# A change to a kernel

A Trainium2 kernel in Tile for eight cores. Each change is traced through the code before it is run; then its result is given, and at the end why.

## The inputs

From the reference program:

~~~python
kernel_name = 'mk_sandwich_d1_jaxref_r2_a9e720'
_drawn_inputs = setup_float32
def setup_float32(seed: int=0):
    np.random.seed(seed)
    _w = jnp.asarray
    def _L0_attn_setup():
        import jax, jax.numpy as jnp
        import numpy as np
        H = 16
        W = 128
        NEG = -1000000000.0
        key = jax.random.key(0)
        k1, k2 = jax.random.split(key)
        x = jax.random.normal(k1, (4, 2048, 512), dtype=jnp.float32)
        w_qkv = jax.random.normal(k2, (512, 1536), dtype=jnp.float32) * 0.02
        return {'x': x, 'w_qkv': w_qkv}
    _L0_attn_in = _L0_attn_setup()
    def _L0_ffn_setup():
        import jax, jax.numpy as jnp
        import numpy as np
        B, S, H, F, E = (8, 1024, 512, 2048, 8)
        INIT_LAMBDA = 0.2
        key = jax.random.key(0)
        ks = jax.random.split(key, 12)
        std = 0.02
        return {'hidden_states': jax.random.normal(ks[0], (B, S, H), jnp.float32), 'gate_w1': jax.random.normal(ks[1], (H, H), jnp.float32) * 0.01, 'gate_b1': jnp.zeros((H,), jnp.float32), 'gate_w2': jax.random.normal(ks[2], (E, H), jnp.float32) * 0.01, 'gate_b2': jnp.full((E,), INIT_LAMBDA, jnp.float32), 'W1': jax.random.normal(ks[3], (F, H), jnp.float32) * std, 'b1': jax.random.normal(ks[4], (F,), jnp.float32) * std, 'W2': jax.random.normal(ks[5], (H, F), jnp.float32) * std, 'b2': jax.random.normal(ks[6], (H,), jnp.float32) * std, 'TW1': jax.random.normal(ks[7], (E, F, H), jnp.float32) * std, 'Tb1': jax.random.normal(ks[8], (E, F), jnp.float32) * std, 'TW2': jax.random.normal(ks[9], (E, H, F), jnp.float32) * std, 'Tb2': jax.random.normal(ks[10], (E, H), jnp.float32) * std}
    _L0_ffn_in = _L0_ffn_setup()
    _d = {'L0_attn_x': _L0_attn_in['x'], 'L0_attn_w_qkv': _L0_attn_in['w_qkv'], 'L0_ffn_gate_w1': _L0_ffn_in['gate_w1'], 'L0_ffn_gate_b1': _L0_ffn_in['gate_b1'], 'L0_ffn_gate_w2': _L0_ffn_in['gate_w2'], 'L0_ffn_gate_b2': _L0_ffn_in['gate_b2'], 'L0_ffn_W1': _L0_ffn_in['W1'], 'L0_ffn_b1': _L0_ffn_in['b1'], 'L0_ffn_W2': _L0_ffn_in['W2'], 'L0_ffn_b2': _L0_ffn_in['b2'], 'L0_ffn_TW1': _L0_ffn_in['TW1'], 'L0_ffn_Tb1': _L0_ffn_in['Tb1'], 'L0_ffn_TW2': _L0_ffn_in['TW2'], 'L0_ffn_Tb2': _L0_ffn_in['Tb2']}
    _x0 = _d['L0_attn_x']
    _d['L0_attn_x'] = jax.random.normal(jax.random.fold_in(jax.random.key(0), 1), (4, 2048, 512), dtype=_x0.dtype)
    del _x0
    return _d
def setup_float32(seed=0):
    import zlib
    import numpy as np
    out = dict(_drawn_inputs(seed))
    spreads = {'L0_ffn_gate_b1': (0.0, 0.737), 'L0_ffn_gate_b2': (0.20000000298023224, 0.2)}
    factors = {'L0_ffn_gate_w1': 3.548, 'L0_ffn_Tb1': 4.153, 'L0_ffn_Tb2': 2.72}
    for name, (base, spread) in spreads.items():
        noise = np.random.default_rng([zlib.crc32(name.encode()), seed]).standard_normal(out[name].shape)
        drawn = base * np.exp(spread * noise) if base else spread * noise
        out[name] = jnp.asarray(drawn.astype(out[name].dtype))
    for name, factor in factors.items():
        out[name] = (out[name] * factor).astype(out[name].dtype)
    return out
def setup_inputs():
    return {k: jnp.asarray(v).astype(jnp.bfloat16) for k, v in setup_float32(0).items()}
~~~

## The kernel

This version passes the check below.

~~~python
from concourse import bass, mybir
from concourse.masks import make_identity
import concourse.tile as tile
BF = mybir.dt.bfloat16
F32 = mybir.dt.float32
ACT = mybir.ActivationFunctionType
ALU = mybir.AluOpType
AX = mybir.AxisListType
from concourse.libnrt import PhysicalAddress, get_dma_mask_from_physical, logical_to_physical_core_id
EPS = 1e-5
def phys_core(arm, rank):
    return logical_to_physical_core_id(arm.logical - arm.logical % 8 + rank, arm.node_id_4 & 1, trn_type="TRN2")
def input_shard_spec():
    c8 = ("core_a", "core_b", "hbm")
    return {
        "L0_attn_x": (("core_a", "core_b"), None, None),
        "L0_ffn_W1": (c8, None),
        "L0_ffn_W2": (None, c8),
        "L0_ffn_TW1": (None, c8, None),
        "L0_ffn_TW2": (None, None, c8),
    }
def kernel(tc, ins, outs):
    nc = tc.nc
    out = outs[0]
    x = ins["L0_attn_x"]
    P = 128
    SC = 32 ** -0.5
    ET = mybir.EngineType
    PE, AC, DV, PL = ET.PE, ET.Activation, ET.DVE, ET.Pool
    from contextlib import ExitStack
    with ExitStack() as es:
        pp = es.enter_context(tc.tile_pool(name="persist", bufs=1))
        big = es.enter_context(tc.tile_pool(name="big", bufs=2))
        psS = es.enter_context(tc.tile_pool(name="psS", bufs=2, space=bass.MemoryType.PSUM))
        psM = es.enter_context(tc.tile_pool(name="psM", bufs=2, space=bass.MemoryType.PSUM))
        psV = es.enter_context(tc.tile_pool(name="psV", bufs=2, space=bass.MemoryType.PSUM))
        sm = es.enter_context(tc.tile_pool(name="small", bufs=6))
        wk = es.enter_context(tc.tile_pool(name="work", bufs=2))
        W1r = pp.tile([P, 2, 8, 4, 128], BF, name="W1r")
        W2r = pp.tile([P, 2, 8, 512], BF, name="W2r")
        wq = W1r[:].rearrange("p a r k f -> p (a r k f)")[:, 0:6144].rearrange("p (k n) -> p k n", k=4)
        gw1n = W2r[:, 0, 0:4, :]
        pid = nc.sync.partition_id()
        half = pid % 2
        x1 = pp.tile([P, 9, 512], BF, name="x1")
        wv = ins["L0_attn_w_qkv"][:, :].rearrange("(k p) n -> p k n", p=P)
        for k in range(2):
            nc.scalar.dma_start(out=wq[:, k, 0:1024], in_=wv[:, k, 0:1024])
        for j in range(9):
            off = (half * (15 - 2 * j) + j) * 128
            nc.sync.dma_start(out=x1[:, j], in_=x[0, bass.ds(off, 128), :])
            if j == 2:
                for k in range(2, 4):
                    nc.sync.dma_start(out=wq[:, k, 0:1024], in_=wv[:, k, 0:1024])
            if j == 5:
                nc.sync.dma_start(out=wq[:, :, 1024:1536], in_=wv[:, :, 1024:1536])
        nc.sync.dma_start(out=gw1n, in_=ins["L0_ffn_gate_w1"][:, :].rearrange("(k p) n -> p k n", p=P))
        w2n = pp.tile([8, 512], BF, name="w2n")
        nc.sync.dma_start(out=w2n[:], in_=ins["L0_ffn_gate_w2"][:, :])
        b2c = pp.tile([8, 1], BF, name="b2c")
        nc.sync.dma_start(out=b2c[:], in_=ins["L0_ffn_gate_b2"][:].rearrange("(p o) -> p o", o=1))
        bn = pp.tile([4, 128], BF, name="bn")
        nc.sync.dma_start(out=bn[:], in_=ins["L0_ffn_gate_b1"][:].rearrange("(a b) -> a b", b=128))
        tb1 = pp.tile([9, 2048], BF, name="tb1")
        nc.sync.dma_start(out=tb1[0:8], in_=ins["L0_ffn_Tb1"][:, :])
        nc.sync.dma_start(out=tb1[8:9], in_=ins["L0_ffn_b1"][:].rearrange("(a b) -> a b", a=1))
        tb2 = pp.tile([9, 512], BF, name="tb2")
        nc.sync.dma_start(out=tb2[0:8], in_=ins["L0_ffn_Tb2"][:, :])
        nc.sync.dma_start(out=tb2[8:9], in_=ins["L0_ffn_b2"][:].rearrange("(a b) -> a b", a=1))
        tw1 = big.tile([P, 16, 512], BF, tag="big", name="tw1")
        tw2 = big.tile([P, 32, 256], BF, tag="big", name="tw2")
        w1n = pp.tile([P, 2, 512], BF, name="w1n")
        w2m = pp.tile([P, 4, 256], BF, name="w2m")
        nc.sync.dma_start(out=w1n[:], in_=ins["L0_ffn_W1"][:, :].rearrange("(k p) n -> p k n", p=P))
        nc.sync.dma_start(out=w2m[:], in_=ins["L0_ffn_W2"][:, :].rearrange("(k p) n -> p k n", p=P))
        for e in range(8):
            nc.sync.dma_start(out=tw1[16 * e:16 * e + 16], in_=ins["L0_ffn_TW1"][e].rearrange("(g f) h -> f g h", f=16))
        for e in range(8):
            nc.sync.dma_start(out=tw2[16 * e:16 * e + 16], in_=ins["L0_ffn_TW2"][e].rearrange("(g h) f -> h g f", h=16))
        ident = pp.tile([P, P], BF, name="ident")
        make_identity(nc, ident[:])
        nhalf = pp.tile([P, 1], F32, name="nhalf")
        nc.gpsimd.memset(nhalf[:], -0.5)
        gmask = pp.tile([P, 16], F32, name="gmask")
        ex8 = pp.tile([8, 8, 16], BF, name="ex8")
        gw1T = pp.tile([P, 4, 512], BF, name="gw1T")
        w2rep = pp.tile([P, 4, P], BF, name="w2rep")
        gb1 = pp.tile([P, 4], F32, name="gb1")
        gb1n = pp.tile([P, 4], F32, name="gb1n")
        xh2T = pp.tile([P, 4, 1024], BF, name="xh2T")
        hp = pp.tile([P, 4, 5], F32, name="hp")
        hs = pp.tile([P, 4], BF, name="hs")
        hsf = pp.tile([P, 4], F32, name="hsf")
        hsall = pp.tile([P, 8, 4], BF, name="hsall")
        ri = pp.tile([P, 8, 16], F32, name="ri")
        idr = ident[:].unsqueeze(1).broadcast_to([P, 4, 128])
        def mm_tile(shape, dt):
            return psM.tile(shape, dt, tag="mm", name="mm")
        def prep_T(k):
            pt = mm_tile([P, 512], BF)
            for o in range(4):
                nc.tensor.transpose(pt[:, o * 128:(o + 1) * 128], gw1n[:, o, k * 128:(k + 1) * 128], ident[:])
            nc.vector.tensor_copy(out=gw1T[:, k], in_=pt[:])
        def prep_misc():
            nc.vector.tensor_reduce(out=gmask[:], in_=ident[:].rearrange("p (e f) -> p f e", f=16), axis=AX.X, op=ALU.add)
            nc.vector.tensor_copy(out=ex8[:], in_=ident[0:8, 0:8].unsqueeze(2).broadcast_to([8, 8, 16]))
            e8 = ex8[:].rearrange("p a b -> p (a b)")
            pw = mm_tile([P, 4, 128], F32)
            for ob in range(4):
                nc.tensor.matmul(pw[:, ob], w2n[:, ob * 128:(ob + 1) * 128], e8, start=True, stop=True)
            nc.vector.tensor_scalar_mul(out=w2rep[:], in0=pw[:], scalar1=1.0 / 2048)
            pb = mm_tile([P, 4], BF)
            nc.tensor.transpose(pb[:], bn[:], ident[0:4, 0:4])
            nc.vector.tensor_copy(out=gb1[:], in_=pb[:])
            nc.vector.tensor_scalar_mul(out=gb1n[:], in0=gb1[:], scalar1=-1.0)
            nc.gpsimd.memset(hp[:, 0:2, 4:5], 0.0)
            nc.vector.tensor_scalar_mul(out=hp[:, 2:4, 4:5], in0=gb1[:, 2:4].unsqueeze(2), scalar1=128.0)
        def ln_stats(src):
            st = sm.tile([P, 6], F32, tag="bnst", name="bnst")
            nc.vector.bn_stats(out=st[:], in_=src)
            ag = sm.tile([P, 2], F32, tag="bnag", name="bnag")
            nc.vector.bn_aggr(out=ag[:], in_=st[:])
            ve = sm.tile([P, 1], F32, tag="ve", name="ve")
            nc.vector.tensor_scalar_add(out=ve[:], in0=ag[:, 1:2], scalar1=EPS)
            rs = sm.tile([P, 1], F32, tag="rs", name="rs")
            nc.gpsimd.tensor_tensor(out=rs[:], in0=ve[:], in1=nhalf[:, 0:1], op=ALU.pow)
            return ag[:, 0:1], rs[:]
        def ln_apply(dst, src, m, rs):
            nc.vector.tensor_scalar(out=dst, in0=src, scalar1=m, scalar2=rs, op0=ALU.subtract, op1=ALU.mult)
        with tc.tile_pool(name="attn", bufs=1) as pa, tc.manual_schedule(engines={PE, AC, DV, PL}):
            QT = pa.tile([P, 4, 1024], BF, name="QT")
            KT = pa.tile([P, 4, 1152], BF, name="KT")
            V = pa.tile([P, 9, 16, 33], BF, name="V")
            nc.gpsimd.memset(V[:, :, :, 32:33], 1.0)
            xT = [pa.tile([P, 4, 384], BF, name=f"xT{c}") for c in range(3)]
            xh = {}
            blk = {}
            dmy = sm.tile([1, 8], F32, tag="dmy", name="dmy")
            st1 = {}
            def As(w):
                st1[w] = ln_stats(x1[:, w])
            def Ap(w):
                xh[w] = wk.tile([P, 512], BF, tag="xh", bufs=4, name="xh")
                ln_apply(xh[w][:], x1[:, w], *st1[w])
            def T(w):
                c, i = divmod(w, 3)
                pt = mm_tile([P, 4, 128], BF)
                for k in range(4):
                    nc.tensor.transpose(pt[:, k], xh[w][:, k * 128:(k + 1) * 128], ident[:])
                (nc.scalar.copy if c == 0 else nc.vector.tensor_copy)(out=xT[c][:, :, i * 128:(i + 1) * 128], in_=pt[:])
            def QK(c, g, which):
                dst, col = ((QT, 0), (KT, 512))[which]
                n = 384 if (c < 2 or which) else 256
                ps = mm_tile([P, 512], F32)
                for k in range(4):
                    nc.tensor.matmul(ps[:, :n], wq[:, k, col + g * 128:col + (g + 1) * 128], xT[c][:, k, :n], start=(k == 0), stop=(k == 3))
                e = nc.scalar.copy if (c == 0 and which) else nc.vector.tensor_copy
                e(out=dst[:, g, c * 384:c * 384 + n], in_=ps[:, :n])
            def VV(w):
                c, i = divmod(w, 3)
                ps = mm_tile([P, 512], F32)
                for k in range(4):
                    nc.tensor.matmul(ps[:], xT[c][:, k, i * 128:(i + 1) * 128], wq[:, k, 1024:1536], start=(k == 0), stop=(k == 3))
                nc.scalar.copy(out=V[:, w, :, 0:32], in_=ps[:].rearrange("p (h e) -> p h e", e=32))
            def s_tiles():
                t = [psS.tile([P, 1024], F32, tag="sc", name="sc") for _ in range(2)]
                return t, [pa.tile([P, 1024], BF, tag="PT", bufs=22, name="PT") for _ in range(2)]
            def s_exp(ps, pt):
                for a, b in zip(ps, pt):
                    nc.scalar.activation(out=b[:], in_=a[:], func=ACT.Exp, scale=SC)
            def D1(w, gp):
                q0 = max(w - 1, 0)
                ps, pt = s_tiles()
                for gg in range(2):
                    for r in range(4):
                        g, o = gp * 2 + gg, (r % 2) * 512 + gg * 256
                        nc.tensor.matmul(ps[r // 2][:, o:o + 256], KT[r * 32:r * 32 + 32, g, w * 128:(w + 1) * 128], QT[r * 32:r * 32 + 32, g, q0 * 128:q0 * 128 + 256], start=True, stop=True)
                        for q in range(2):
                            blk[(w, q0 + q, g * 4 + r)] = pt[r // 2][:, o + q * 128:o + (q + 1) * 128]
                s_exp(ps, pt)
            def D2(w, n):
                ps, pt = s_tiles()
                for g in range(4):
                    for r in range(4):
                        o = (r % 2) * 512 + g * 128
                        nc.tensor.matmul(ps[r // 2][:, o:o + 128], KT[r * 32:r * 32 + 32, g, w * 128:(w + 1) * 128], QT[r * 32:r * 32 + 32, g, n * 128:(n + 1) * 128], start=True, stop=True)
                        blk[(w, n, g * 4 + r)] = pt[r // 2][:, o:o + 128]
                s_exp(ps, pt)
            att = {}
            xh2 = {}
            def PV(n, hf):
                ks = [w for w in (n - 1, n, n + 1) if w >= 0]
                if hf == 0:
                    att[n] = wk.tile([P, 512], BF, tag="att", bufs=3, name="att")
                ps = psV.tile([P, 8, 33], F32, tag="pv", name="pv")
                for hh in range(8):
                    h = hf * 8 + hh
                    for w in ks:
                        nc.tensor.matmul(ps[:, hh], blk[(w, n, h)], V[:, w, h], start=(w == ks[0]), stop=(w == ks[-1]))
                r = ri[:, n, hf * 8:hf * 8 + 8]
                nc.vector.reciprocal(out=r, in_=ps[:, :, 32])
                nc.vector.tensor_tensor(out=att[n][:, hf * 256:(hf + 1) * 256].rearrange("p (h e) -> p h e", e=32), in0=ps[:, :, 0:32], in1=r.unsqueeze(2).broadcast_to([P, 8, 32]), op=ALU.mult)
            st2 = {}
            def L1(n):
                st2[n] = ln_stats(att[n][:])
            def L2(n):
                y = wk.tile([P, 512], BF, tag="y", name="y")
                ln_apply(y[:], att[n][:], *st2[n])
                nc.vector.tensor_tensor(out=x1[:, n], in0=x1[:, n], in1=y[:], op=ALU.add)
                st2[n] = ln_stats(x1[:, n])
            def L3(n):
                xh2[n] = wk.tile([P, 512], BF, tag="xh2", name="xh2")
                ln_apply(xh2[n][:], x1[:, n], *st2[n])
            def T3(n):
                pt = mm_tile([P, 4, 128], BF)
                for k in range(4):
                    nc.tensor.transpose(pt[:, k], xh2[n][:, k * 128:(k + 1) * 128], ident[:])
                nc.vector.tensor_copy(out=xh2T[:, :, n * 128:(n + 1) * 128], in_=pt[:])
            def G(c, o):
                t0, n = ((0, 384), (384, 384), (768, 128), (896, 128))[c]
                ps = psS.tile([P, 384], F32, tag="sc", name="gps") if o % 2 and (c, o) != (0, 1) else mm_tile([P, 384], F32)
                for k in range(4):
                    nc.tensor.matmul(ps[:, :n], gw1T[:, k, o * 128:(o + 1) * 128], xh2T[:, k, t0:t0 + n], start=(k == 0), stop=(k == 3))
                gj = wk.tile([P, 384], BF, tag="gj", name="gj")
                if c == 3 and o >= 2:
                    nc.vector.tensor_scalar(out=gj[:, :n], in0=ps[:, :n], scalar1=gb1n[:, o:o + 1], scalar2=0.0, op0=ALU.max, op1=ALU.add, accum_out=hp[:, o, c:c + 1])
                else:
                    nc.scalar.activation(out=gj[:, :n], in_=ps[:, :n], func=ACT.Relu, bias=gb1[:, o:o + 1], accum_out=hp[:, o, c:c + 1])
            def DG(w):
                nc.scalar.activation(out=dmy[:], in_=gb1[0:1, 0:1].broadcast_to([1, 8]), func=ACT.Gelu_apprx_tanh)
            env = dict(As=As, Ap=Ap, L1=L1, L2=L2, L3=L3, DG=DG, T=T, QK=QK, VV=VV, D1=D1, D2=D2, PV=PV, T3=T3, G=G, PT_=prep_T, PM=prep_misc)
            def run(text):
                for tok in text.split():
                    name, *a = tok.split(":")
                    if name == "QKb":
                        c, g = map(int, a)
                        QK(c, g, 0)
                        QK(c, g, 1)
                    else:
                        env[name](*map(int, a))
            run("""
            As:0 As:1 Ap:0 T:0 As:2 Ap:1 T:1 Ap:2 T:2 QKb:0:0 QKb:0:1 As:3
            D1:0:0 As:4 QKb:0:2 Ap:3 QKb:0:3
            D1:0:1 Ap:4 T:3 VV:0 As:5 T:4
            D1:1:0 VV:1 Ap:5 T:5 QK:1:0:0 As:6
            D1:1:1 VV:2 Ap:6 QK:1:1:0 As:7
            D2:1:2 QK:1:2:0 QK:1:3:0 PV:0:0 Ap:7
            D1:2:0 PV:0:1 As:8 QK:1:0:1 L1:0
            D1:2:1 QK:1:1:1 Ap:8 QK:1:2:1 L2:0
            D2:2:3 QK:1:3:1 PV:1:0 PV:1:1 L3:0
            D1:3:0 L1:1 VV:3 T:6 T:7
            D1:3:1 L2:1 T3:0 VV:4 T:8
            D2:3:4 L3:1 PV:2:0 PV:2:1 PM
            D1:4:0 L1:2 QK:2:0:0 QK:2:1:0 VV:5
            D1:4:1 L2:2 T3:1 QK:2:2:0 QK:2:3:0 QK:2:0:1
            D2:4:5 L3:2 PV:3:0 PV:3:1 PT_:0
            D1:5:0 L1:3 QK:2:1:1 QK:2:2:1 T3:2 PT_:1
            D1:5:1 L2:3 QK:2:3:1 VV:6
            D2:5:6 L3:3 PV:4:0 PV:4:1
            D1:6:0 L1:4 VV:7 T3:3 PT_:2
            D1:6:1 L2:4 VV:8 PT_:3
            D2:6:7 L3:4 PV:5:0 PV:5:1
            D2:8:7 L1:5 T3:4 G:0:0 G:0:1
            D1:7:0 L2:5 PV:6:0 PV:7:0
            D1:7:1 L3:5 T3:5 PV:6:1 L1:6 PV:7:1 L1:7 DG:0
            L2:6 G:0:2 G:0:3 L2:7 G:1:0 L3:6 G:1:1 G:1:2 T3:6 G:1:3 L3:7 G:2:0 G:2:1
            G:2:2 G:2:3 T3:7 G:3:0 G:3:2 G:3:1 G:3:3
            """)
            nc.vector.tensor_reduce(out=hsf[:], in_=hp[:], axis=AX.X, op=ALU.add)
            nc.vector.tensor_copy(out=hs[:], in_=hsf[:])
        with tc.tile_pool(name="ffn", bufs=1) as pf:
            with tc.collective(replica_groups=[list(range(8))], shared_outs=[hsall[:], W1r[:], W2r[:]], sems=5) as cc:
                s = cc.sems
                inc = cc.remote_dma_broadcast_einops(hsall[:], hs[:], remote_sem=s[0], repeat="R p f -> S p R f")
                cc.wait_inc(s[0], inc, acquire=[hsall[:]])
                def m_tile(wt, fb, u):
                    if fb == 0:
                        ps = psS.tile([P, 2, 4, 128], F32, tag="sc", name="mg")
                        hbs = [(u * 2 + i, ps[:, i]) for i in range(2)]
                    elif u == 0:
                        hbs = [(i, psV.tile([P, 4, 128], F32, tag="pv", name="mg")[:]) for i in range(2)]
                    else:
                        hbs = [(2 + i, psM.tile([P, 4, 128], F32, tag="mm", name="mg")[:]) for i in range(2)]
                    for hb, ps in hbs:
                        lhs = w1n[:, fb, hb * 128:(hb + 1) * 128] if wt == 0 else w2m[:, hb, fb * 128:(fb + 1) * 128]
                        nc.tensor.matmul(ps, lhs, idr, start=True, stop=False)
                    return hbs
                def m_add(wt, fb, hbs, S):
                    for hb, ps in hbs:
                        for q in range(8):
                            lhs = tw1[:, fb * 8 + q, hb * 128:(hb + 1) * 128] if wt == 0 else tw2[:, hb * 8 + q, fb * 128:(fb + 1) * 128]
                            nc.tensor.matmul(ps[:, :, q * 16:(q + 1) * 16], lhs, G[:], start=False, stop=(q == 7))
                        (nc.vector.tensor_copy if hb == 1 else nc.scalar.copy)(out=S[:, :, 0, hb], in_=ps)
                        nc.vector.tensor_copy(out=S[:, :, 1, hb], in_=S[:, :, 0, hb])
                def m_send(wt, fb, S):
                    dst = (W1r[:, fb].rearrange("p r k f -> p r (k f)"), W2r[:, fb])[wt]
                    sem = s[1 + wt * 2 + fb]
                    inc = cc.remote_dma_broadcast_einops(dst, S[:].rearrange("p b t k f -> p (b t) (k f)"), remote_sem=sem, rearrange="R P S F -> S P R F")
                    cc.wait_inc(sem, inc, acquire=[dst])
                with tc.manual_schedule(engines={PE, AC, DV}):
                    t00 = [m_tile(0, 0, u) for u in range(2)]
                    t01 = [m_tile(0, 1, 0)]
                    pg = psM.tile([P, 4], F32, tag="mm", name="pg")
                    nc.tensor.matmul(pg[:], ex8[:].rearrange("p a b -> p (a b)"), b2c[:].broadcast_to([8, 4]), start=True, stop=False)
                    hv = hsall[:].rearrange("p (b t) o -> p t o b", t=2)
                    for t in range(2):
                        for ob in range(4):
                            nc.tensor.matmul(pg[:], w2rep[:, ob], hv[:, t, ob], start=False, stop=(t == 1 and ob == 3))
                    G = pp.tile([P, 4, 16], BF, name="G")
                    nc.vector.tensor_tensor(out=G[:], in0=gmask[:].unsqueeze(1).broadcast_to([P, 4, 16]), in1=pg[:].unsqueeze(2).broadcast_to([P, 4, 16]), op=ALU.mult)
                    go = pp.tile([9, P], BF, name="go")
                    nc.gpsimd.memset(go[:], 1.0)
                    vb = nc.vector.partition_id() // 2
                    S00 = pf.tile([P, 4, 2, 4, 128], BF, tag="S", bufs=2, name="S")
                    for hbs in t00:
                        m_add(0, 0, hbs, S00)
                    m_send(0, 0, S00)
                    t01.append(m_tile(0, 1, 1))
                    S01 = pf.tile([P, 4, 2, 4, 128], BF, tag="S", bufs=2, name="S")
                    for hbs in t01:
                        m_add(0, 1, hbs, S01)
                    m_send(0, 1, S01)
                    t10 = [m_tile(1, 0, u) for u in range(2)]
                    S10 = pf.tile([P, 4, 2, 4, 128], BF, tag="S", bufs=2, name="S")
                    for hbs in t10:
                        m_add(1, 0, hbs, S10)
                    m_send(1, 0, S10)
                    pg8 = psM.tile([8, 4], F32, tag="mm", name="pg8")
                    nc.tensor.matmul(pg8[:], ident[0:8, 0:8], b2c[:].broadcast_to([8, 4]), start=True, stop=False)
                    for t in range(2):
                        for ob in range(4):
                            nc.tensor.matmul(pg8[:], w2rep[:, ob].rearrange("p (e f) -> p f e", f=16)[:, 0], hv[:, t, ob], start=False, stop=(t == 1 and ob == 3))
                    g8 = pp.tile([8, 4], F32, name="g8")
                    nc.vector.tensor_copy(out=g8[:], in_=pg8[:])
                    nc.vector.tensor_copy(out=go[0:8, :], in_=g8[:, bass.ds(vb, 1)].broadcast_to([8, P]))
                    pmb = psM.tile([P, 16], F32, tag="mm", name="pmb")
                    for fb in range(16):
                        nc.tensor.matmul(pmb[:, fb:fb + 1], tb1[:, fb * 128:(fb + 1) * 128], go[:, 0:1], start=True, stop=True)
                    mb1 = pp.tile([P, 16], F32, name="mb1")
                    nc.vector.tensor_copy(out=mb1[:], in_=pmb[:])
                    t11 = [m_tile(1, 1, u) for u in range(2)]
                    S11 = pf.tile([P, 4, 2, 4, 128], BF, tag="S", bufs=2, name="S")
                    for hbs in t11:
                        m_add(1, 1, hbs, S11)
                    m_send(1, 1, S11)
            stage = pf.tile([P, 8, 8, 512], BF, name="stage")
            with tc.collective(replica_groups=[list(range(8))], shared_outs=[stage[:]], sems=8) as cc, tc.manual_schedule(engines={PE}):
                s = cc.sems
                uT = [big.tile([P, 16, 512], BF, tag="big", name="uT") for _ in range(2)]
                n1 = 0
                for fb in range(2):
                    for c in range(2):
                        for R in range(8):
                            if n1 % 2 == 0:
                                ps = psS.tile([P, 512], F32, tag="sc", name="u")
                            else:
                                ps = psM.tile([P, 512], F32, tag="mm", name="u")
                            n1 += 1
                            for k in range(4):
                                nc.tensor.matmul(ps[:], W1r[:, fb, R, k], xh2T[:, k, c * 512:(c + 1) * 512], start=(k == 0), stop=(k == 3))
                            nc.scalar.activation(out=uT[c][:, fb * 8 + R], in_=ps[:], func=ACT.Gelu_apprx_tanh, bias=mb1[:, R * 2 + fb:R * 2 + fb + 1])
                for j in range(8):
                    c, t = divmod(j, 4)
                    ps = psV.tile([P, 512], F32, tag="pv", name="o")
                    nc.tensor.matmul(ps[:], go[:], tb2[:], start=True, stop=False)
                    for fb in range(2):
                        for R in range(8):
                            nc.tensor.matmul(ps[:], uT[c][:, fb * 8 + R, t * 128:(t + 1) * 128], W2r[:, fb, R], start=False, stop=(fb == 1 and R == 7))
                    m, rs = ln_stats(ps[:])
                    y = wk.tile([P, 512], BF, tag="y", name="y")
                    ln_apply(y[:], ps[:], m, rs)
                    ot = stage[:, j, 0]
                    nc.vector.tensor_tensor(out=ot, in0=x1[:, j], in1=y[:], op=ALU.add)
                    for arm in tc.SwitchCoreId([mybir.EngineType.Pool, mybir.EngineType.SP], n=256):
                        rank = arm.logical % 8
                        src = phys_core(arm, rank)
                        dst = phys_core(arm, 0)
                        pa = PhysicalAddress.from_phys(dst)
                        if rank:
                            cc.remote_dma(stage[:, j, rank], ot, remote_sem=s[j], pid=pa.pnc, routing_id=pa.rid, dma_engine_mask=get_dma_mask_from_physical(src, dst))
                        else:
                            if j == 0:
                                cc.wait_entry_barrier(synchronizes=[])
                            n = sum(bin(get_dma_mask_from_physical(phys_core(arm, r), dst)).count("1") for r in range(1, 8))
                            cc.wait_inc(s[j], n, acquire=[stage[:, j]])
                            for t2 in range(2):
                                jj = 15 - j if t2 else j
                                nc.sync.dma_start(out=out[:, jj * 128:(jj + 1) * 128, :].rearrange("b p f -> p b f"), in_=stage[:, j].rearrange("p (b t) f -> p t b f", t=2)[:, t2])
~~~

## The check

Each version is built for the chip and then run in the instruction-level simulator with its race detector on. The run must end, and the outputs must be finite and agree with the reference within bounds. A version can fail by a data race, a semaphore race, a deadlock, NaN or inf, wrong values, a read of memory that it has not written, or a refusal by the build. The simulator fills memory that was never written with NaN and refuses most reads of bytes that still belong to an earlier tile. Tile gives a tile its slot at its first write; tiles of one tag take their slots in the order in which the code first writes them, while other ready work may be reordered; a deadlock over slots is found when the kernel is built.

## Change 1, to the kernel above

~~~diff
--- before.py
+++ after.py
@@ -31,15 +31,15 @@
     with ExitStack() as es:
         pp = es.enter_context(tc.tile_pool(name="persist", bufs=1))
         big = es.enter_context(tc.tile_pool(name="big", bufs=2))
-        psS = es.enter_context(tc.tile_pool(name="psS", bufs=2, space=bass.MemoryType.PSUM))
-        psM = es.enter_context(tc.tile_pool(name="psM", bufs=2, space=bass.MemoryType.PSUM))
-        psV = es.enter_context(tc.tile_pool(name="psV", bufs=2, space=bass.MemoryType.PSUM))
         sm = es.enter_context(tc.tile_pool(name="small", bufs=6))
         wk = es.enter_context(tc.tile_pool(name="work", bufs=2))
         W1r = pp.tile([P, 2, 8, 4, 128], BF, name="W1r")
         W2r = pp.tile([P, 2, 8, 512], BF, name="W2r")
         wq = W1r[:].rearrange("p a r k f -> p (a r k f)")[:, 0:6144].rearrange("p (k n) -> p k n", k=4)
         gw1n = W2r[:, 0, 0:4, :]
+        pst = ExitStack()
+        psS = pst.enter_context(tc.tile_pool(name="psS", bufs=2, space=bass.MemoryType.PSUM))
+        psM = pst.enter_context(tc.tile_pool(name="psM", bufs=4, space=bass.MemoryType.PSUM))
         pid = nc.sync.partition_id()
         half = pid % 2
         x1 = pp.tile([P, 9, 512], BF, name="x1")
@@ -88,7 +88,7 @@
         gb1 = pp.tile([P, 4], F32, name="gb1")
         gb1n = pp.tile([P, 4], F32, name="gb1n")
         xh2T = pp.tile([P, 4, 1024], BF, name="xh2T")
-        hp = pp.tile([P, 4, 5], F32, name="hp")
+        hp = pp.tile([P, 4, 6], F32, name="hp")
         hs = pp.tile([P, 4], BF, name="hs")
         hsf = pp.tile([P, 4], F32, name="hsf")
         hsall = pp.tile([P, 8, 4], BF, name="hsall")
@@ -118,15 +118,20 @@
         def ln_stats(src):
             st = sm.tile([P, 6], F32, tag="bnst", name="bnst")
             nc.vector.bn_stats(out=st[:], in_=src)
+            return ln_rest(st[:])
+        def ln_rest(st):
             ag = sm.tile([P, 2], F32, tag="bnag", name="bnag")
-            nc.vector.bn_aggr(out=ag[:], in_=st[:])
+            nc.vector.bn_aggr(out=ag[:], in_=st)
             ve = sm.tile([P, 1], F32, tag="ve", name="ve")
             nc.vector.tensor_scalar_add(out=ve[:], in0=ag[:, 1:2], scalar1=EPS)
             rs = sm.tile([P, 1], F32, tag="rs", name="rs")
             nc.gpsimd.tensor_tensor(out=rs[:], in0=ve[:], in1=nhalf[:, 0:1], op=ALU.pow)
             return ag[:, 0:1], rs[:]
-        def ln_apply(dst, src, m, rs):
-            nc.vector.tensor_scalar(out=dst, in0=src, scalar1=m, scalar2=rs, op0=ALU.subtract, op1=ALU.mult)
+        def ln_apply(dst, src, m, rs, eng=nc.vector):
+            eng.tensor_scalar(out=dst, in0=src, scalar1=m, scalar2=rs, op0=ALU.subtract, op1=ALU.mult)
+        warm = mm_tile([P, 4, 128], F32)
+        for _ in range(12):
+            nc.tensor.matmul(warm[:], ident[:], idr, start=True, stop=True)
         with tc.tile_pool(name="attn", bufs=1) as pa, tc.manual_schedule(engines={PE, AC, DV, PL}):
             QT = pa.tile([P, 4, 1024], BF, name="QT")
             KT = pa.tile([P, 4, 1152], BF, name="KT")
@@ -141,7 +146,7 @@
                 st1[w] = ln_stats(x1[:, w])
             def Ap(w):
                 xh[w] = wk.tile([P, 512], BF, tag="xh", bufs=4, name="xh")
-                ln_apply(xh[w][:], x1[:, w], *st1[w])
+                ln_apply(xh[w][:], x1[:, w], *st1[w], eng=nc.gpsimd if w >= 6 else nc.vector)
             def T(w):
                 c, i = divmod(w, 3)
                 pt = mm_tile([P, 4, 128], BF)
@@ -192,7 +197,7 @@
                 ks = [w for w in (n - 1, n, n + 1) if w >= 0]
                 if hf == 0:
                     att[n] = wk.tile([P, 512], BF, tag="att", bufs=3, name="att")
-                ps = psV.tile([P, 8, 33], F32, tag="pv", name="pv")
+                ps = mm_tile([P, 8, 33], F32)
                 for hh in range(8):
                     h = hf * 8 + hh
                     for w in ks:
@@ -203,10 +208,20 @@
             st2 = {}
             def L1(n):
                 st2[n] = ln_stats(att[n][:])
+            half_st = {}
+            def LH(n, hf):
+                if hf == 0:
+                    half_st[n] = sm.tile([P, 2, 6], F32, tag="bnst2", name="bnst2")
+                nc.vector.bn_stats(out=half_st[n][:, hf], in_=att[n][:, hf * 256:(hf + 1) * 256])
+                if hf == 1:
+                    st2[n] = ln_rest(half_st[n][:])
             def L2(n):
                 y = wk.tile([P, 512], BF, tag="y", name="y")
                 ln_apply(y[:], att[n][:], *st2[n])
-                nc.vector.tensor_tensor(out=x1[:, n], in0=x1[:, n], in1=y[:], op=ALU.add)
+                (nc.gpsimd if n < 5 else nc.vector).tensor_tensor(out=x1[:, n], in0=x1[:, n], in1=y[:], op=ALU.add)
+                if n >= 5:
+                    st2[n] = ln_stats(x1[:, n])
+            def LS(n):
                 st2[n] = ln_stats(x1[:, n])
             def L3(n):
                 xh2[n] = wk.tile([P, 512], BF, tag="xh2", name="xh2")
@@ -215,20 +230,28 @@
                 pt = mm_tile([P, 4, 128], BF)
                 for k in range(4):
                     nc.tensor.transpose(pt[:, k], xh2[n][:, k * 128:(k + 1) * 128], ident[:])
-                nc.vector.tensor_copy(out=xh2T[:, :, n * 128:(n + 1) * 128], in_=pt[:])
+                if n < 7:
+                    nc.vector.tensor_copy(out=xh2T[:, :, n * 128:(n + 1) * 128], in_=pt[:])
+                else:
+                    nc.vector.tensor_copy(out=xh2T[:, 0:2, n * 128:(n + 1) * 128], in_=pt[:, 0:2])
+                    nc.scalar.copy(out=xh2T[:, 2:4, n * 128:(n + 1) * 128], in_=pt[:, 2:4])
+            def HS(_):
+                nc.vector.tensor_copy(out=hp[:, :, 3:4], in_=hp[:, :, 4:5])
+                nc.vector.tensor_reduce(out=hsf[:], in_=hp[:, :, 0:4], axis=AX.X, op=ALU.add)
+            gcol = (0, 1, 2, 5)
             def G(c, o):
                 t0, n = ((0, 384), (384, 384), (768, 128), (896, 128))[c]
-                ps = psS.tile([P, 384], F32, tag="sc", name="gps") if o % 2 and (c, o) != (0, 1) else mm_tile([P, 384], F32)
+                ps = mm_tile([P, 384], F32)
                 for k in range(4):
                     nc.tensor.matmul(ps[:, :n], gw1T[:, k, o * 128:(o + 1) * 128], xh2T[:, k, t0:t0 + n], start=(k == 0), stop=(k == 3))
                 gj = wk.tile([P, 384], BF, tag="gj", name="gj")
                 if c == 3 and o >= 2:
-                    nc.vector.tensor_scalar(out=gj[:, :n], in0=ps[:, :n], scalar1=gb1n[:, o:o + 1], scalar2=0.0, op0=ALU.max, op1=ALU.add, accum_out=hp[:, o, c:c + 1])
+                    nc.vector.tensor_scalar(out=gj[:, :n], in0=ps[:, :n], scalar1=gb1n[:, o:o + 1], scalar2=0.0, op0=ALU.max, op1=ALU.add, accum_out=hp[:, o, gcol[c]:gcol[c] + 1])
                 else:
-                    nc.scalar.activation(out=gj[:, :n], in_=ps[:, :n], func=ACT.Relu, bias=gb1[:, o:o + 1], accum_out=hp[:, o, c:c + 1])
+                    nc.scalar.activation(out=gj[:, :n], in_=ps[:, :n], func=ACT.Relu, bias=gb1[:, o:o + 1], accum_out=hp[:, o, gcol[c]:gcol[c] + 1])
             def DG(w):
                 nc.scalar.activation(out=dmy[:], in_=gb1[0:1, 0:1].broadcast_to([1, 8]), func=ACT.Gelu_apprx_tanh)
-            env = dict(As=As, Ap=Ap, L1=L1, L2=L2, L3=L3, DG=DG, T=T, QK=QK, VV=VV, D1=D1, D2=D2, PV=PV, T3=T3, G=G, PT_=prep_T, PM=prep_misc)
+            env = dict(As=As, Ap=Ap, L1=L1, LH=LH, HS=HS, L2=L2, L3=L3, LS=LS, DG=DG, T=T, QK=QK, VV=VV, D1=D1, D2=D2, PV=PV, T3=T3, G=G, PT_=prep_T, PM=prep_misc)
             def run(text):
                 for tok in text.split():
                     name, *a = tok.split(":")
@@ -241,66 +264,65 @@
             run("""
             As:0 As:1 Ap:0 T:0 As:2 Ap:1 T:1 Ap:2 T:2 QKb:0:0 QKb:0:1 As:3
             D1:0:0 As:4 QKb:0:2 Ap:3 QKb:0:3
-            D1:0:1 Ap:4 T:3 VV:0 As:5 T:4
-            D1:1:0 VV:1 Ap:5 T:5 QK:1:0:0 As:6
-            D1:1:1 VV:2 Ap:6 QK:1:1:0 As:7
-            D2:1:2 QK:1:2:0 QK:1:3:0 PV:0:0 Ap:7
-            D1:2:0 PV:0:1 As:8 QK:1:0:1 L1:0
-            D1:2:1 QK:1:1:1 Ap:8 QK:1:2:1 L2:0
-            D2:2:3 QK:1:3:1 PV:1:0 PV:1:1 L3:0
-            D1:3:0 L1:1 VV:3 T:6 T:7
-            D1:3:1 L2:1 T3:0 VV:4 T:8
-            D2:3:4 L3:1 PV:2:0 PV:2:1 PM
-            D1:4:0 L1:2 QK:2:0:0 QK:2:1:0 VV:5
-            D1:4:1 L2:2 T3:1 QK:2:2:0 QK:2:3:0 QK:2:0:1
-            D2:4:5 L3:2 PV:3:0 PV:3:1 PT_:0
-            D1:5:0 L1:3 QK:2:1:1 QK:2:2:1 T3:2 PT_:1
-            D1:5:1 L2:3 QK:2:3:1 VV:6
-            D2:5:6 L3:3 PV:4:0 PV:4:1
-            D1:6:0 L1:4 VV:7 T3:3 PT_:2
-            D1:6:1 L2:4 VV:8 PT_:3
-            D2:6:7 L3:4 PV:5:0 PV:5:1
-            D2:8:7 L1:5 T3:4 G:0:0 G:0:1
-            D1:7:0 L2:5 PV:6:0 PV:7:0
-            D1:7:1 L3:5 T3:5 PV:6:1 L1:6 PV:7:1 L1:7 DG:0
-            L2:6 G:0:2 G:0:3 L2:7 G:1:0 L3:6 G:1:1 G:1:2 T3:6 G:1:3 L3:7 G:2:0 G:2:1
-            G:2:2 G:2:3 T3:7 G:3:0 G:3:2 G:3:1 G:3:3
+            D1:0:1 Ap:4 As:5 VV:0 T:3 T:4
+            D1:1:0 VV:1 Ap:5 QK:1:0:0 As:6 Ap:6 T:5
+            D1:1:1 VV:2 QK:1:1:0 As:7 Ap:7
+            D2:1:2 QK:1:2:0 QK:1:3:0 PV:0:0 As:8 Ap:8
+            D1:2:0 PV:0:1 QK:1:0:1 L1:0
+            D1:2:1 QK:1:1:1 QK:1:2:1 L2:0 T:6
+            D2:2:3 PV:1:0 PV:1:1 QK:1:3:1 LS:0
+            D1:3:0 L1:1 T:7 T:8 VV:3
+            D1:3:1 L3:0 L2:1 VV:4 T3:0
+            D2:3:4 PV:2:0 PV:2:1 LS:1 PM
+            D1:4:0 L1:2 QK:2:0:0 QK:2:1:0 L3:1 VV:5
+            D1:4:1 L2:2 QK:2:2:0 QK:2:3:0 T3:1 QK:2:0:1
+            D2:4:5 PV:3:0 PV:3:1 LS:2 PT_:0
+            D1:5:0 L1:3 QK:2:1:1 L3:2 QK:2:2:1 PT_:1
+            D1:5:1 L2:3 T3:2 QK:2:3:1 VV:6
+            D2:5:6 PV:4:0 PV:4:1 LS:3
+            D1:6:0 L1:4 VV:7 PT_:2 L3:3
+            D1:6:1 L2:4 VV:8 T3:3 PT_:3
+            D1:7:0 LS:4 PV:5:0 PV:5:1
+            D1:7:1 L1:5 PV:6:0 L3:4
+            D2:6:7 PV:6:1 L2:5 T3:4 L1:6
+            D2:8:7 L3:5 G:0:0 G:0:1 L2:6 T3:5 DG:0 G:0:2
+            PV:7:0 LH:7:0 PV:7:1 LH:7:1 L3:6 G:0:3 T3:6 G:1:0 G:1:1 L2:7 G:1:2 G:1:3 G:2:0 G:2:1 L3:7
+            G:2:2 G:2:3 HS:0 T3:7 G:3:0 G:3:2 G:3:1 G:3:3
             """)
-            nc.vector.tensor_reduce(out=hsf[:], in_=hp[:], axis=AX.X, op=ALU.add)
-            nc.vector.tensor_copy(out=hs[:], in_=hsf[:])
-        with tc.tile_pool(name="ffn", bufs=1) as pf:
+            nc.vector.tensor_tensor(out=hs[:], in0=hsf[:], in1=hp[:, :, 5], op=ALU.add)
+        pst.close()
+        with tc.tile_pool(name="ffn", bufs=1) as pf, tc.tile_pool(name="psF", bufs=8, space=bass.MemoryType.PSUM, reuse_waits="tile") as psF:
+            stage = pf.tile([P, 8, 8, 512], BF, name="stage")
+            def f_tile(shape, dt=F32):
+                return psF.tile(shape, dt, tag="f", name="f")
+            def s_buf(i):
+                return stage[:, 4 + i].rearrange("p (b t) (k f) -> p b t k f", t=2, k=4)
             with tc.collective(replica_groups=[list(range(8))], shared_outs=[hsall[:], W1r[:], W2r[:]], sems=5) as cc:
                 s = cc.sems
                 inc = cc.remote_dma_broadcast_einops(hsall[:], hs[:], remote_sem=s[0], repeat="R p f -> S p R f")
                 cc.wait_inc(s[0], inc, acquire=[hsall[:]])
                 def m_tile(wt, fb, u):
-                    if fb == 0:
-                        ps = psS.tile([P, 2, 4, 128], F32, tag="sc", name="mg")
-                        hbs = [(u * 2 + i, ps[:, i]) for i in range(2)]
-                    elif u == 0:
-                        hbs = [(i, psV.tile([P, 4, 128], F32, tag="pv", name="mg")[:]) for i in range(2)]
-                    else:
-                        hbs = [(2 + i, psM.tile([P, 4, 128], F32, tag="mm", name="mg")[:]) for i in range(2)]
+                    hbs = [(u * 2 + i, f_tile([P, 4, 128])) for i in range(2)]
                     for hb, ps in hbs:
                         lhs = w1n[:, fb, hb * 128:(hb + 1) * 128] if wt == 0 else w2m[:, hb, fb * 128:(fb + 1) * 128]
-                        nc.tensor.matmul(ps, lhs, idr, start=True, stop=False)
+                        nc.tensor.matmul(ps[:], lhs, idr, start=True, stop=False)
                     return hbs
                 def m_add(wt, fb, hbs, S):
                     for hb, ps in hbs:
                         for q in range(8):
                             lhs = tw1[:, fb * 8 + q, hb * 128:(hb + 1) * 128] if wt == 0 else tw2[:, hb * 8 + q, fb * 128:(fb + 1) * 128]
                             nc.tensor.matmul(ps[:, :, q * 16:(q + 1) * 16], lhs, G[:], start=False, stop=(q == 7))
-                        (nc.vector.tensor_copy if hb == 1 else nc.scalar.copy)(out=S[:, :, 0, hb], in_=ps)
+                        (nc.vector.tensor_copy if hb == 1 else nc.scalar.copy)(out=S[:, :, 0, hb], in_=ps[:])
                         nc.vector.tensor_copy(out=S[:, :, 1, hb], in_=S[:, :, 0, hb])
                 def m_send(wt, fb, S):
                     dst = (W1r[:, fb].rearrange("p r k f -> p r (k f)"), W2r[:, fb])[wt]
                     sem = s[1 + wt * 2 + fb]
-                    inc = cc.remote_dma_broadcast_einops(dst, S[:].rearrange("p b t k f -> p (b t) (k f)"), remote_sem=sem, rearrange="R P S F -> S P R F")
+                    inc = cc.remote_dma_broadcast_einops(dst, S.rearrange("p b t k f -> p (b t) (k f)"), remote_sem=sem, rearrange="R P S F -> S P R F")
                     cc.wait_inc(sem, inc, acquire=[dst])
                 with tc.manual_schedule(engines={PE, AC, DV}):
+                    pg = f_tile([P, 4])
                     t00 = [m_tile(0, 0, u) for u in range(2)]
                     t01 = [m_tile(0, 1, 0)]
-                    pg = psM.tile([P, 4], F32, tag="mm", name="pg")
                     nc.tensor.matmul(pg[:], ex8[:].rearrange("p a b -> p (a b)"), b2c[:].broadcast_to([8, 4]), start=True, stop=False)
                     hv = hsall[:].rearrange("p (b t) o -> p t o b", t=2)
                     for t in range(2):
@@ -311,21 +333,21 @@
                     go = pp.tile([9, P], BF, name="go")
                     nc.gpsimd.memset(go[:], 1.0)
                     vb = nc.vector.partition_id() // 2
-                    S00 = pf.tile([P, 4, 2, 4, 128], BF, tag="S", bufs=2, name="S")
+                    S00 = s_buf(0)
                     for hbs in t00:
                         m_add(0, 0, hbs, S00)
                     m_send(0, 0, S00)
                     t01.append(m_tile(0, 1, 1))
-                    S01 = pf.tile([P, 4, 2, 4, 128], BF, tag="S", bufs=2, name="S")
+                    S01 = s_buf(1)
                     for hbs in t01:
                         m_add(0, 1, hbs, S01)
                     m_send(0, 1, S01)
                     t10 = [m_tile(1, 0, u) for u in range(2)]
-                    S10 = pf.tile([P, 4, 2, 4, 128], BF, tag="S", bufs=2, name="S")
+                    S10 = s_buf(2)
                     for hbs in t10:
                         m_add(1, 0, hbs, S10)
                     m_send(1, 0, S10)
-                    pg8 = psM.tile([8, 4], F32, tag="mm", name="pg8")
+                    pg8 = f_tile([8, 4])
                     nc.tensor.matmul(pg8[:], ident[0:8, 0:8], b2c[:].broadcast_to([8, 4]), start=True, stop=False)
                     for t in range(2):
                         for ob in range(4):
@@ -333,35 +355,29 @@
                     g8 = pp.tile([8, 4], F32, name="g8")
                     nc.vector.tensor_copy(out=g8[:], in_=pg8[:])
                     nc.vector.tensor_copy(out=go[0:8, :], in_=g8[:, bass.ds(vb, 1)].broadcast_to([8, P]))
-                    pmb = psM.tile([P, 16], F32, tag="mm", name="pmb")
+                    pmb = f_tile([P, 16])
                     for fb in range(16):
                         nc.tensor.matmul(pmb[:, fb:fb + 1], tb1[:, fb * 128:(fb + 1) * 128], go[:, 0:1], start=True, stop=True)
                     mb1 = pp.tile([P, 16], F32, name="mb1")
                     nc.vector.tensor_copy(out=mb1[:], in_=pmb[:])
                     t11 = [m_tile(1, 1, u) for u in range(2)]
-                    S11 = pf.tile([P, 4, 2, 4, 128], BF, tag="S", bufs=2, name="S")
+                    S11 = s_buf(3)
                     for hbs in t11:
                         m_add(1, 1, hbs, S11)
                     m_send(1, 1, S11)
-            stage = pf.tile([P, 8, 8, 512], BF, name="stage")
             with tc.collective(replica_groups=[list(range(8))], shared_outs=[stage[:]], sems=8) as cc, tc.manual_schedule(engines={PE}):
                 s = cc.sems
                 uT = [big.tile([P, 16, 512], BF, tag="big", name="uT") for _ in range(2)]
-                n1 = 0
                 for fb in range(2):
                     for c in range(2):
                         for R in range(8):
-                            if n1 % 2 == 0:
-                                ps = psS.tile([P, 512], F32, tag="sc", name="u")
-                            else:
-                                ps = psM.tile([P, 512], F32, tag="mm", name="u")
-                            n1 += 1
+                            ps = f_tile([P, 512])
                             for k in range(4):
                                 nc.tensor.matmul(ps[:], W1r[:, fb, R, k], xh2T[:, k, c * 512:(c + 1) * 512], start=(k == 0), stop=(k == 3))
                             nc.scalar.activation(out=uT[c][:, fb * 8 + R], in_=ps[:], func=ACT.Gelu_apprx_tanh, bias=mb1[:, R * 2 + fb:R * 2 + fb + 1])
                 for j in range(8):
                     c, t = divmod(j, 4)
-                    ps = psV.tile([P, 512], F32, tag="pv", name="o")
+                    ps = f_tile([P, 512])
                     nc.tensor.matmul(ps[:], go[:], tb2[:], start=True, stop=False)
                     for fb in range(2):
                         for R in range(8):
~~~

### Trace

1. Hunks in order.
 - PSUM pools: `psV` goes, `psM` gets `bufs=4`, and `psS`/`psM` move into a second stack, `pst`.
 - `hp` grows to `[P, 4, 6]`.
 - `ln_stats` is split, with `ln_rest` taking the aggregation; `ln_apply` gains `eng`; 12 `warm` matmuls go into a `mm` tile.
 - `Ap` runs on `nc.gpsimd` for `w >= 6`; `PV` takes a `mm` tile.
 - `LH`, `LS` and `HS` are new; `L2` adds on GpSimd for n < 5; `T3(7)` is evacuated by two engines; `G` always uses `mm` and writes through `gcol`.
 - The `run` text is reordered.
 - The final sum becomes one `tensor_tensor`; `pst.close()`; `psF` has 8 buffers of tag `f`.
 - `stage` moves up and `s_buf` views replace the `S` tiles; all FFN PSUM tiles become `f`.

2. PSUM space. `psS` holds two tiles `[P, 1024]` F32, which is 4096 bytes or 2 banks each, so 4 banks. `psM` holds 4 tiles of at most 2048 bytes, so 4 banks. The total is 8, and the Trainium skill's PSUM page gives 8 banks of 2 KiB per partition. After `pst.close()`, `psF` takes 8. It fits.

3. Warm-up. `warm[:]` is `[P, 4, 128]` F32, exactly one bank; `ident` is written by `make_identity` and `idr` is its broadcast. `mm_tile` is defined above. Nobody reads `warm`, and its slot is freed after the twelfth matmul. Closed.

4. `hp` columns. `PM` writes column 4. `G` writes 0, 1, 2 for c = 0..2 and 5 for c = 3. `HS` copies column 4 to 3 and sums `hp[:, :, 0:4]`; all twelve `G:0`, `G:1`, `G:2` tokens stand before `HS:0`. The last line adds `hp[:, :, 5]`, after `G:3:3`. Each of the five terms is counted once, in F32, with one rounding into `hs`. Closed.

5. GpSimd operands. `ln_apply` with `eng=nc.gpsimd` reads `x1`, `ag`, `rs` and writes `xh`, all SBUF. The `L2` add reads `x1` and `y`, SBUF as well. The rule that GpSimd cannot touch PSUM is kept.

6. `T3(7)`. DVE reads `pt[:, 0:2]` and ACT reads `pt[:, 2:4]`, both in one bank. The PSUM page counts two readers of one bank and quadrant as a collision. The two reads belong to one tile, and Tile serializes two engines on one bank within a tensor. Closed.

7. Slots of `PT` (22 buffers, two per D step, so it is enough for step k that the readers of steps 0 to k-11 are placed before it). The new list runs D1:0:0 (0), D1:0:1 (1), ..., D2:3:4 (10), D1:4:0 (11), ..., D2:8:7 (22). For step 11 that is D1:0:0, last read by `PV:1:0` on the D2:2:3 line. For step 15 (D1:5:1) the newest of these is D2:1:2, last read by `PV:2:1` on the D2:3:4 line. For step 21 (D2:6:7) the newest is D2:3:4, read by `PV:4:1` on the D2:5:6 line. For step 22 the newest is D1:4:0, read by `PV:3:0` and `PV:4:0`. No cycle.

8. Slots of `xh` (4). `Ap:6` needs `T:2`, `Ap:7` needs `T:3`, `Ap:8` needs `T:4`; all stand earlier in the text. `xh2` (2): `L3:2` follows `T3:0`, and `L3:7` follows `T3:5`. `att` (3): `PV:6:0` follows `L2:3`, and `PV:7:0` follows `L2:4`. Closed.

9. Do the moved tokens still read written data? In the `T` to `QK` chain, `T(w)` does `c, i = divmod(w, 3)` and writes `xT[c][:, :, i * 128:(i + 1) * 128]`. For chunk 1: `T:3` writes columns 0..127, `T:4` 128..255, `T:5` 256..383. `QK` has `n = 384 if (c < 2 or which) else 256`, so `QK(1, 0, 0)` streams `xT[1][:, k, :384]`.

10. The new lines are:
 `D1:0:1 Ap:4 As:5 VV:0 T:3 T:4`
 `D1:1:0 VV:1 Ap:5 QK:1:0:0 As:6 Ap:6 T:5`
 Before, the second line was `Ap:5 T:5 QK:1:0:0 As:6`. Now `QK:1:0:0` is traced ahead of `T:5`. Does anything else write columns 256..383 of `xT[1]` first? `xT` is `[pa.tile([P, 4, 384], BF, name=f"xT{c}") for c in range(3)]`, and only `T` writes it. `VV:1` touches `xT[0]`. No memset covers it.

11. Could the scheduler put `T:5` first? Dependencies are taken from the traced order: the matmul reads the bytes, and the later copy of `T:5` is a write after that read, so the copy is made to wait for the matmul. `tc.manual_schedule(engines={PE, AC, DV, PL})` also keeps the engines in the order of the text. So in all four k-matmuls of `QK:1:0:0`, columns 256..383 are read before any write, on every schedule.

12. What do the bytes hold? `attn` is the first SBUF pool opened above `work`, so no earlier pool's tiles lie there. The memory is unwritten and the simulator's fill is NaN. Those NaN columns would go to `QT[:, 0, 640:768]`, which is query block 5 of head group 0, and on into `D2:4:5` and `D1:5:0`. No later token repeats `QK:1:0:0`, so nothing mends it.

13. The other chunk reads. `QKb:0:0` follows `T:2`. `QK:1:1:0` comes on the next line, after `T:5`. `QK:2:0:0` is on the D1:4:0 line, after `T:7 T:8`. `VV:3` needs `T:3`, and `VV:6` needs `T:6`. `G:1:0` needs `T3:3`, `T3:4`, `T3:5`, which all stand earlier; `G:2:0` needs `T3:6`; `G:3:0` needs `T3:7`. PV inputs: `PV:5:0` needs D2:4:5, D1:5:0, D1:6:0 and `VV:6`; `PV:6:1` needs D1:7:1; `PV:7:0` needs D2:6:7, D2:8:7 and `VV:8`. All stand earlier, so only `QK:1:0:0` is misplaced.

14. FFN tiles. First writes run t00 (4), t01 (2), `pg` (1), then the second t01 pair as tiles 7 and 8. Tile 8 takes the slot of `pg`, whose last reader, the `tensor_tensor` that writes `G`, is earlier in the text. `s_buf(i)` views `stage[:, 4 + i]`, `[P, 8, 512]` split as 4×2×4×128, and the four buffers are distinct. How the second collective's entry orders remote writes into `stage` against those sends is left to the builder; it comes far later than step 10.

15. Forecast. The read of `xT[1][:, :, 256:384]` by `QK:1:0:0` before `T:5` is certain and early, and it is a read of memory never written. If the simulator let it pass as data, the same fault would show as NaN in `QT`; the root is the unwritten read, so that class is forecast first.

Verdict before the run: it reads memory that it has not written, or goes out of bounds (chance of passing: 3 in 100).

### Result

The version read memory that it had not written, or went out of bounds.

~~~text
concourse.bass_interp.WorkerFailure: Worker process crashed during simulation: 1 (exit code 1), 2 (exit code 1), 3 (exit code 1), 4 (exit code 1), 5 (exit code 1), 6 (exit code 1), 7 (exit code 1), 8 (exit code 1)
Worker 1 raised RuntimeError: Attempt to read data for sbuf tensor xT1_208 (id: 36) accessed memory that's partially uninitialized
(The other workers' errors are in this exception's `raised`, and on stderr.)
~~~

## Trying a fix

Steps 9 to 11 found it: `xT1_208` is `xT[1]`, and the partially uninitialized part is columns 256 to 383, streamed by `QK:1:0:0` ahead of `T:5`. The repair must put `T:5` before that token; every other reader is placed correctly.

~~~diff
--- before.py
+++ after.py
@@ -266,5 +266,5 @@
             D1:0:0 As:4 QKb:0:2 Ap:3 QKb:0:3
             D1:0:1 Ap:4 As:5 VV:0 T:3 T:4
-            D1:1:0 VV:1 Ap:5 QK:1:0:0 As:6 Ap:6 T:5
+            D1:1:0 VV:1 Ap:5 T:5 QK:1:0:0 As:6 Ap:6
             D1:1:1 VV:2 QK:1:1:0 As:7 Ap:7
             D2:1:2 QK:1:2:0 QK:1:3:0 PV:0:0 As:8 Ap:8
~~~

`T:3`, `T:4` and `T:5` now fill all 384 columns before `QK:1:0:0`, and `Ap:5` still precedes `T:5`. No tile is added, and the `xh` slots for `Ap:6` need only `T:2`. What remains is what the early stop hid: the half-row statistics, the `psF` pool with `reuse_waits`, and the sends out of `stage` before the second collective. Their orders look sound, so passing is likely. Chance of passing: 85 in 100.

The patched version passed the check.

The pass confirms that `T:5` ahead of `QK:1:0:0` cures the fault and that no second fault stopped the run; the patched version was not run on a chip. The patch gives up only the late place of `T:5` and keeps `Ap:6` early. Moving `QK:1:0:0` behind `T:5` at the end of the line would mend it too. No run tested the other hunks singly.

## Why change 1 failed

The rule comes from the code: a chunk must be filled by all three of its `T` tokens before a `QK` with `n` = 384 reads it. The old line `Ap:5 T:5 QK:1:0:0` kept that order in the first kernel. A chip would be harmed too (not run): leftover SBUF bytes would be projected into query block 5 of head group 0, and no later token rewrites them.

The trace in hindsight. The forecast was right. Steps 9 to 11 decided it and hold. Step 12 follows the bad block into `D2:4:5` and `D1:5:0`; `D1:6:0`, with `q0` = 5, reads it as well. Step 11 rests on how `tc.manual_schedule` and Tile keep traced order, which is not printed in full; the message agrees with it. Step 14 left the ordering of peers' writes into `stage` against the sends open; the patched version passes with those lines unchanged, so the simulator raises no objection there, which says nothing about a chip.

To carry over. When tokens of a hand-ordered schedule are moved, list for each consumer the full column range it reads and check that every producer of that range, here all three `T` of a chunk, is traced before it.
